# A change to a kernel

A Trainium2 kernel in raw Bass. Each change is traced through the code before it is run; then its result is given, and at the end why.

## The inputs

From the reference program:

~~~python
kernel_name = 'mk_metaformer_d1_conv_nhwc256_r2_9c6d52'
~~~

The reference program's inputs, by name, type and shape:

~~~text
x: float32 [1, 256, 64, 128]
L0_conv_protein_pair: float32 [1, 256, 256, 64]
L0_conv_compound_pair: float32 [1, 64, 64, 64]
L0_conv_z_mask: float32 [1, 256, 64, 1]
L0_conv_ln_w: float32 [128]
L0_conv_ln_b: float32 [128]
L0_conv_lnc_w: float32 [64]
L0_conv_lnc_b: float32 [64]
L0_conv_gate_w: float32 [128, 64]
L0_conv_gate_b: float32 [64]
L0_conv_lin_w: float32 [128, 64]
L0_conv_lin_b: float32 [64]
L0_conv_eg_w: float32 [128, 128]
L0_conv_eg_b: float32 [128]
L0_conv_as_w: float32 [64, 128]
L0_conv_as_b: float32 [128]
L0_ffn_Wr: float32 [128, 8]
L0_ffn_br: float32 [8]
L0_ffn_ln_g: float32 [8, 128]
L0_ffn_ln_b: float32 [8, 128]
L0_ffn_W1: float32 [8, 128, 512]
L0_ffn_b1: float32 [8, 512]
L0_ffn_W2: float32 [8, 512, 128]
L0_ffn_b2: float32 [8, 128]
~~~

## The kernel

This version passes the check below. Parts that the changes do not touch are left out, as marked.

~~~python
import numpy as np
import concourse.bass as bass
from concourse import mybir
from contextlib import ExitStack
f32 = mybir.dt.float32
bf16 = mybir.dt.bfloat16
ALU = mybir.AluOpType
ACT = mybir.ActivationFunctionType
AX = mybir.AxisListType
P = 128
NP, NC, E, C = 256, 64, 128, 64
IC = NP // P
TG = 4
GROUPS = IC * NC // TG
GH = GROUPS // IC
# ... lines 16 to 18 left out
NE, D, H = 8, 128, 512
HC = H // P
NL = NE - 1
NG = 2 * NL
N = NP * NC
RB = 2
TR = RB * P
CAP = N + TR
# ... lines 27 to 29 left out
ROWS = NL * CAP + TR
SCALE = 16.0
ROW = D + 8
# ... lines 33 to 43 stand in the diff
u32 = mybir.dt.uint32
def pipeline(eng, count, unroll, stages, depth=2, before=None, after=None):
    longest = max(max(lag) if isinstance(lag, tuple) else lag for lag, _ in stages)
    peel = -(-(longest + depth) // unroll)
    def step(n, u, top):
        for lag, stage in stages:
            if isinstance(lag, tuple):
                at_work = [not isinstance(n, int) or 0 <= n - l < top for l in lag]
                if any(at_work):
                    stage(n, u, at_work)
                continue
            if isinstance(n, int) and not 0 <= n - lag < top:
                continue
            stage(n - lag, (u - lag) % unroll)
    for n in range(peel * unroll):
        if before and n % unroll == 0:
            before(n)
        step(n, n % unroll, count)
    if after:
        assert after[0] >= count - 1
    with eng.Fori(peel, count // unroll) as t:
        if before:
            before(t * unroll)
        for u in range(unroll):
            step(t * unroll + u, u, count)
    if after and after[0] == count - 1:
        after[1]()
    for n in range(count, count + longest):
        if before and n % unroll == 0:
            before(n)
        step(n, n % unroll, count)
        if after and after[0] == n:
            after[1]()
def wait_reuse(eng, sem, n, depth, base=0):
    if isinstance(n, int) and n < depth:
        if base:
            eng.wait_ge(sem, base)
        return
    eng.wait_ge(sem, n + (base - depth + 1))
def two_lists(eng, stages, before=None):
# ... lines 84 to 103 left out
def build(nc, x, pp, cp, z_mask, ln_w, ln_b, lnc_w, lnc_b, gate_w, gate_b, lin_w, lin_b, eg_w, eg_b,
          as_w, as_b, Wr, br, ffn_g, ffn_b, W1, b1, W2, b2, out, g_dram, row_dram, row2_dram):
    with ExitStack() as ctx:
        def sb(name, shape, dt=f32):
            return ctx.enter_context(nc.sbuf_tensor(name, shape, dt))
# ... lines 109 to 112 left out
        AB = ABz[:, NC:NC + IC * C * NC].rearrange("p (h c j) -> p h c j", h=IC, c=C)
        ABT = sb("ABT", [P, C // 2, P])
        CPz = sb("CPz", [P, C, NC])
        B = sb("B", [P, NC, C])
        CPraw = B
# ... lines 118 to 140 stand in the diff
        xnm, xvv, xrs, xsh = (work[:, a:a + 64].rearrange("p (s t) -> p s t", s=4) for a in (5296, 5360, 5424, 5488))
        Mk = sb("Mk", [P, IC * NC])
        Wz = sb("Wz", [P, 2 * C + E])
        colv = sb("colv", [P, 8])
        asz = sb("asz", [P, 2, E])
        asr = AB[:, 0, 0:2, :].rearrange("p c j -> p (c j)")
        Wr_ident = sb("Wr_ident", [P, NE + P])
        Wrs = Wr_ident[:, 0:NE]
        ident = Wr_ident[:, NE:]
# ... lines 150 to 159 left out
        xk = ABTf[:, 0:2048].rearrange("p (s t e) -> p s t e", s=4, t=TG)
        L = work[:, 3072:3584].rearrange("p (j e) -> p j e", e=NE)
        M1, M2, S1, S2, DL, LT, PA, PB, PT, PID = range(10)
        idx = sb("idx", [P, NC], u32)
        tot = sb("tot", [P, NG], bf16)
        run = sb("run", [P, NG])
        IG = sb("IG", [P, NG])
# ... lines 167 to 171 left out
        tau = sb("tau", [P, 1])
        taui = work[:, 5608:5609].bitcast(i32)
        nti = work[:, 0:2 * NG].bitcast(i32).rearrange("p (v g) -> p v g", v=2)
# ... lines 175 to 186 stand in the diff
                self.oh = take(oh, NE * nj).rearrange("p (j e) -> p j e", e=NE)
                self.rank = take(rank, NG * nj).rearrange("p (g j) -> p g j", g=NG)
                self.ohp = take(ohp, NG * nj // 2).bitcast(bf16).rearrange("p (g j) -> p g j", g=NG)
# ... lines 190 to 195 stand in the diff
        W1s = flat[:, 8192:12288].rearrange("p (e h) -> p e h", e=NE)
        W2s = flat[:, 12288:16384].rearrange("p (e k d) -> p e k d", e=NE, k=HC)
        b1r = CPz[0:1, :, :].rearrange("p c j -> p (c j)")
        ABf = AB[:, :, :, :].rearrange("p h c j -> p (h c j)")
        b2s = ABf[0:1, 0:NE * D]
        b2p = ABf[0:1, 1024:2560].bitcast(bf16).rearrange("p (r n) -> p r n", r=3)
# ... lines 202 to 213 stand in the diff
        gbT = ABf[:, 3200:3216]
        Am = ABf[:, 3328:4352].rearrange("p (e m) -> p e m", e=NE)
        Hf = ABf[:, 0:2 * RB * H].rearrange("p (e q h) -> p e q h", e=2, q=2)
# ... lines 217 to 221 left out
        mean16 = ABf[0:1, 4352:4480]
        ps = [ctx.enter_context(nc.psum_tensor(f"ps{i}", [P, 512], f32)) for i in range(8)]
        S = {n: sem(n) for n in (
# ... lines 225 to 233 stand in the diff
        s = type("S", (), S)
        x_loaded = [sem(f"x_loaded{u}") for u in range(XS)]
        g_stored = [sem(f"g_stored{u}") for u in range(4)]
        g_loaded = [sem(f"g_loaded{u}") for u in range(4)]
        pp_loaded = [sem(f"pp_loaded{u}") for u in range(IC)]
        moved = [sem(f"moved{u}") for u in range(4)]
        scattered = sem("scattered")
        fw_loaded = sem("fw_loaded")
# ... lines 242 to 251 left out
        def _(sp):
# ... lines 253 to 257 left out
            def load_x(n, u):
# ... lines 259 to 265 left out
                if u % 4 == 0:
                    for q in range(2):
                        sp.dma_start(CPraw[q * C:(q + 1) * C, bass.ds(n * 2, 8), :],
                                     cpv[:, bass.ds(n * 2, 8), :]).then_inc(s.cp_loaded, 16)
            for n in range(GROUPS):
                load_x(n, n % XS)
            for h in range(IC):
                if h == 0:
                    for v in range(4):
                        sp.wait_ge(g_stored[v], 16 * (GROUPS // 4))
                else:
# ... lines 277 to 298 stand in the diff
                sp.dma_start(rows_of[NL * CAP:ROWS, :].rearrange("(p b) r -> p b r", b=RB), pad[:, :, 0:width]).then_inc(s.pads_out, 16)
            sp.wait_ge(s.cnt_done, 1)
            for v, (rows_of, width) in enumerate(lists):
                _, counts = nc.values_load_multi_w_load_instructions(nti[0:1, 1, v * NL:(v + 1) * NL], [mybir.EngineType.SP],
                                                                     min_val=0, max_val=N)
                for g in range(NL):
                    sp.dma_start(rows_of[bass.ds(counts[g] + g * CAP, TR), :].rearrange("(p b) r -> p b r", b=RB),
                                 pad[:, :, 0:width]).then_inc(s.pads_out, 16)
            sp.wait_ge(s.f_step, FSTEPS)
            for r in range(3):
                sp.dma_start(b2K[r:r + 1, :], b2p[:, r, :]).then_inc(s.b3f_dma, 16)
# ... lines 310 to 314 left out
            def load_tile(n, u, c, p):
# ... lines 316 to 321 left out
                rows_of, width = lists[p]
# ... lines 323 to 325 left out
        def _(pool):
# ... lines 327 to 337 left out
            pool.affine_select(out=ident[:, :], in_=ident[:, :], compare_op=ALU.not_equal, fill=1.0,
                               base=0, pattern=[[-1, P]], channel_multiplier=1).then_inc(s.p_setup, 1)
# ... lines 340 to 342 left out
            pool.affine_select(out=tri[:, :], in_=tri[:, :], compare_op=ALU.is_ge, fill=0.0,
                               base=-1, pattern=[[1, P]], channel_multiplier=-1).then_inc(s.p_setup, 1)
# ... lines 345 to 360 left out
            rs_x(0, 0)
            for n in range(GROUPS):
                if n % XB == 1 and n // XB + 1 < GROUPS // XB:
# ... lines 364 to 375 stand in the diff
                    if n >= 4:
                        pool.wait_ge(moved[n % 4], 16 * TG * (n // 4))
                    for j in range(TG * n, TG * (n + 1)):
                        pool.indirect_dma_start(row_dram, bass.IndirectOffsetOnAxis(ap=idx[:, j:j + 1], axis=0),
                                                rows[:, j, :], None).then_inc(moved[n % 4], 16)
                def set_keep(b):
                    pool.memset(choices[b].keep, 1.0).then_inc(s.keep_set, 1)
                    pool.wait_ge(s.keep_set, 2 * b + 1)
                    pool.memset(choices[b].keep[:, :, 0:1], 0.0).then_inc(s.keep_set, 1)
                def scatter(j0, j1):
                    for j in range(j0, j1):
# ... lines 387 to 394 stand in the diff
                        move_rows(g)
                    pool.wait_ge(s.blk_done, 2 * PAIRS)
                    set_keep(1)
                    set_keep(2)
# ... lines 399 to 413 stand in the diff
            last_row = pool.to_reg(ROWS - 1)
            def store_tile(n, u, c, p):
                pool.wait_ge(s.y_done, n + 1)
                pool.sem_inc(s.store_next, 1)
                for b in range(RB):
# ... lines 419 to 421 left out
                    else:
                        pool.indirect_dma_start(out_rows, bass.IndirectOffsetOnAxis(ap=Rw[:, u, b, TOK:TOK + 1].bitcast(u32), axis=0),
                                                Rw[:, u, b, 0:D], None, bounds_check=last_token, oob_is_err=False).then_inc(o_stored[u], 16)
# ... lines 425 to 428 left out
        def _(act):
            col = lambda a: a.rearrange("(p o) -> p o", o=1)
# ... lines 431 to 450 left out
            def norm_x(n, u):
# ... lines 452 to 455 left out
                for t in (2, 3):
                    c = u % XB * TG + t
                    i = act.activation(zh[:, u % 2, t, :], xr[:, u, t, :], ACT.Identity, bias=xsh[:, v, c:c + 1],
                                       scale=xrs[:, v, c:c + 1])
# ... lines 460 to 485 left out
            for h in range(IC):
                for m in range(C // 2 // 4):
                    act.wait_ge(s.abT_psum, h * 8 + m + 1)
# ... lines 489 to 495 stand in the diff
                                   ps[2 + m % 4][:, :].rearrange("p (c j) -> p c j", c=8), ACT.Copy).then_inc(s.blk_copied, 1)
                for q in range(PAIRS):
                    if q >= 4 or h:
                        act.wait_ge(s.blk_done, PAIRS * h + q - 3 if q >= 4 else PAIRS * h)
                    act.activation(ppc[:, q % 4, :, :, :], PPb[:, :, :].rearrange("p i (k c) -> p c k i", c=C)[:, 2 * q:2 * q + 2, :, :],
# ... lines 501 to 543 stand in the diff
                        a = act.activation(W2h[:, e, 0, :, :], W2s[:, e, :, :], ACT.Copy, scale=SCALE)
                    a.then_inc(s.w2_high, 1)
                    act.activation(mean16, meanw[0:1, :], ACT.Copy, scale=SCALE)
                    act.wait_ge(s.ft_setup, 1)
                    act.activation(gbT, ps[7][:, 0:2 * NE], ACT.Copy).then_inc(s.gb_kept, 1)
                    act.wait_ge(s.gb_kept, 1)
# ... lines 550 to 556 stand in the diff
            def xT_high(n, u, c, p):
                act.wait_ge(s.xT_psum, n + 1)
                act.activation(xTp[:, u % 5, 0, :], ps[u % 2][:, 0:TR], ACT.Copy).then_inc(s.xT_hi, 1)
# ... lines 560 to 572 left out
        def _(dve):
# ... lines 574 to 576 left out
            def stat_x(b):
                st, m = xstats, xmv
# ... lines 579 to 658 left out
            for q in range(2):
                lo, hi = q * C, (q + 1) * C
                dve.tensor_copy(CPz[lo:hi, q::2, :], CPraw[lo:hi, :, q::2].rearrange("k j c -> k c j")).then_inc(s.cp_done, 1)
            def choose(b):
                h, j0, j1 = BATCHES[b]
                nj, c = j1 - j0, choices[b]
                tails = [TAIL * b]
                def tail(i):
                    i.then_inc(s.tail, 1)
                    tails[0] += 1
                    dve.wait_ge(s.tail, tails[0])
# ... lines 670 to 680 stand in the diff
                    tail(dve.tensor_tensor(c.eqs, L[:, j0:j1, :], bc(c.m12[:, M1 + r, :]), ALU.is_equal))
                    tail(dve.tensor_tensor(c.eqs, c.eqs, k8, ALU.mult))
                    tail(dve.tensor_reduce(c.m12[:, S1 + r, :], c.eqs, AX.X, ALU.max))
# ... lines 684 to 695 left out
                for v, group in ((0, PT), (1, PID)):
                    i = dve.tensor_tensor(c.ohp[:, v * NL:(v + 1) * NL, :], c.m12[:, group, :].rearrange("p (o j) -> p o j", o=1).broadcast_to(lj),
                                          over(IG[:, v * NL:(v + 1) * NL], lj), ALU.is_equal)
                tail(i)
# ... lines 700 to 711 stand in the diff
                dve.tensor_copy(rows[:, j0:j1, TOK:TOK + 1].rearrange("p j o -> p (j o)").bitcast(i32), tokid[:, h, j0:j1])
                dve.tensor_tensor(run[:, :], run[:, :], ps[7][:, 64:64 + NG], ALU.add)
                tail(dve.tensor_tensor(c.base, c.base, ps[7][:, 0:NG], ALU.add))
                if b == len(BATCHES) - 1:
                    dve.tensor_copy(nti[:, 1, :], run[:, :]).then_inc(s.cnt_done, 1)
# ... lines 717 to 720 left out
                if h:
                    for u in range(4):
                        dve.wait_ge(moved[u], 16 * NC // 4)
# ... lines 724 to 726 left out
                dve.wait_ge(s.w_given, b + 1)
                dve.tensor_scalar(rows[:, j0:j1, WLO:WHI + 1], rows[:, j0:j1, WLO:WHI + 1], 1.0 / SCALE, None, ALU.mult).then_inc(s.tail_done, 1)
# ... lines 729 to 801 stand in the diff
                i.then_inc(s.table, 1)
                steps[0] += 1
                dve.wait_ge(s.table, steps[0])
# ... lines 805 to 878 left out
        def _(pe):
# ... lines 880 to 898 left out
            def proj(n, u):
                pe.wait_ge(s.zT_copied, n + 1)
                wait_reuse(pe, s.ab_done, n, 2)
                for t in range(TG):
                    o = ps[2 + 2 * (u % 2) + t // 2][:, (t % 2) * 256:(t % 2) * 256 + 256]
                    i = pe.matmul(o, zT[:, u % 2, t, :], Wz[:, :], start=True, stop=True)
                i.then_inc(s.proj_done, 1)
# ... lines 906 to 912 stand in the diff
                for m in range(C // 2 // 4):
                    if h:
# ... lines 915 to 917 left out
                    if m < 2 and h:
                        pe.wait_ge(s.bT_copied, GH * h)
                    for a in range(4):
# ... lines 921 to 928 stand in the diff
                def beside_zeros(k, c, d):
                    at = NC + (k * C + c) * NC
# ... lines 931 to 933 left out
                for m in range(8):
                    if m >= 4:
                        pe.wait_ge(s.blk_copied, 8 * h + m - 3)
                    elif h:
                        pe.wait_ge(s.as_mul, GH * h)
                        pe.wait_ge(s.x1T_copied, GH * h)
                    for a in range(0, 8, 2):
# ... lines 941 to 943 left out
                        pe.wait_ge(s.pp_copied, PAIRS * h + c // 2 + 1)
                        for d in range(2):
# ... lines 946 to 997 stand in the diff
            def xT(n, u, c, p):
                if p:
# ... lines 1000 to 1062 left out
~~~

## The check

Each version is built for the chip and then run in the instruction-level simulator with its race detector on. The run must end, and the outputs must be finite and agree with the reference within bounds. A version can fail by a data race, a semaphore race, a deadlock, NaN or inf, wrong values, a read of memory that it has not written, or a refusal by the build. The simulator fills memory that was never written with NaN and refuses most reads of bytes that still belong to an earlier tile.

## Change 1, to the kernel above

~~~diff
--- before.py
+++ after.py
@@ -33,11 +33,11 @@
 R1, RS, SH, WLO, WHI, TOK, POS = range(D, D + 7)
 XN = ROW
 ROW2 = ROW + D
-X1LAG = 4
-STEPS = GH + X1LAG
-SPLIT = 28
+HEAD = 4
+SPLIT = 32
 BATCHES = ((0, 0, NC), (1, 0, SPLIT), (1, SPLIT, NC))
-AHEAD = 7
+AHEAD = 10
+MAGIC = float(0x5F3759DF)
 BIG = 3.0e38
 f16 = mybir.dt.float16
 i32 = mybir.dt.int32
@@ -118,23 +118,17 @@
         rows = sb("rows", [P, NC, ROW])
         xr = rows[:, :, :].rearrange("p j r -> p (j r)")[:, 0:XS * TG * E].rearrange("p (s t e) -> p s t e", s=XS, t=TG)
         work = sb("work", [P, 5632])
+        bh = work[:, 0:512].rearrange("p (s e) -> p s e", s=2)
+        bT = work[:, 1024:1536].rearrange("p (s e) -> p s e", s=2)
+        bst = work[:, 512:896].rearrange("p (j v) -> p j v", v=6)
+        x1st = work[:, 1536:1920].rearrange("p (j v) -> p j v", v=6)
         zh = work[:, 0:1024].rearrange("p (s t e) -> p s t e", s=2, t=TG)
         zT = work[:, 1024:2048].rearrange("p (s t e) -> p s t e", s=2, t=TG)
         ppc = work[:, 0:2048].rearrange("p (s d k i) -> p s d k i", s=4, d=2, k=IC)
         x1T = work[:, 2048:3072].rearrange("p (s t e) -> p s t e", s=2, t=TG)
         sg = work[:, 2048:5120].rearrange("p (s t w) -> p s t w", s=4, t=TG)
         gr = work[:, 3584:5632].rearrange("p (s t e) -> p s t e", s=4, t=TG)
-        stats_ = sb("stats", [P, 96])
-        mv_ = sb("mv", [P, 80])
-        vv_ = sb("vv", [P, 24])
-        rs_ = sb("rs", [P, 24])
-        shift_ = sb("shift", [P, 8])
-        stats2 = stats_[:, :].rearrange("p (s t v) -> p s t v", s=2, t=2 * TG)
-        mv2 = mv_[:, :].rearrange("p (s v t) -> p s v t", s=2, v=5)
-        vv2, rs2 = (a[:, :].rearrange("p (s t) -> p s t", s=2) for a in (vv_, rs_))
-        shift2 = shift_[:, :].rearrange("p (s t) -> p s t", s=2)
-        rsm_ = sb("rsm", [P, 8])
-        rsm2 = rsm_[:, :].rearrange("p (s t) -> p s t", s=2)
+        bsc = sb("bsc", [P, 2, NC])
         half = sb("half", [P, XB * TG])
         xstats = work[:, 5120:5216].rearrange("p (t v) -> p t v", t=XB * TG)
         xmv = work[:, 5216:5296].rearrange("p (v t) -> p v t", v=5)
@@ -175,12 +169,13 @@
         ntf = work[:, 64:64 + 8 * NG].rearrange("p (v g) -> p v g", v=8)
         Q = work[:, 320:328]
         gbM = sb("gbM", [2 * NE, 2 * NE])
-        TAIL, FSTEPS = 25, 16
+        STATS = 16
+        TAIL, FSTEPS = STATS + 23, 16
         EL = 4
         first_row = work[0:1, 512:512 + 2 * TP].bitcast(i32)
         experts = work[0:1, 768:768 + EL + 2 * TP + RING].bitcast(i32)
         class Choice:
-            def __init__(self, space, nj, eqs, oh, rank, ohp, keep, m12, base):
+            def __init__(self, space, nj, eqs, oh, rank, ohp, keep, m12, base, stat):
                 def take(start, size):
                     return space[:, start:start + size]
                 self.eqs = take(eqs, NE * nj).rearrange("p (j e) -> p j e", e=NE)
@@ -190,6 +185,7 @@
                 self.keep = take(keep, NG * nj // 2).bitcast(bf16).rearrange("p (g j) -> p g j", g=NG)
                 self.m12 = take(m12, 10 * nj).rearrange("p (v j) -> p v j", v=10)
                 self.base = take(base, NG)
+                self.stat = take(stat, 11 * nj)
         flat = PPb[:, :, :].rearrange("p a b -> p (a b)")
         W1h = flat[:, 0:4096].bitcast(f16).rearrange("p (e r h) -> p e r h", e=NE, r=2)
         W2h = flat[:, 4096:8192].bitcast(f16).rearrange("p (e r k d) -> p e r k d", e=NE, r=2, k=HC)
@@ -202,12 +198,15 @@
         b2K = ABf[:, 2560:3072].bitcast(bf16)
         nk = NG * SPLIT // 2
         at = 4480 + 2 * NE * SPLIT
-        choices = [Choice(work, NC, 2048, 2560, 2048, 2944, 4224, 3584, 4672),
-                   Choice(ABf, SPLIT, 4480, 4480 + NE * SPLIT, at, at + 2 * nk, at + 3 * nk, at + 4 * nk, at + 4 * nk + 10 * SPLIT),
-                   Choice(work, NC - SPLIT, 0, 512, 1024, 2816, 3712, 4608, 5376)]
-        at += 4 * nk + 10 * SPLIT + NG
+        choices = [Choice(work, NC, 2048, 2560, 2048, 2944, 4224, 3584, 4672, 4704),
+                   Choice(ABf, SPLIT, 4480, 4480 + NE * SPLIT, at, at + 2 * nk, at + 3 * nk, at + 4 * nk, at + 4 * nk + 10 * SPLIT,
+                          at + 4 * nk + 10 * SPLIT + NG),
+                   Choice(work, NC - SPLIT, 0, 512, 1024, 2816, 3712, 4608, 5376, 3584)]
+        at += 4 * nk + 21 * SPLIT + NG
         choices[2].keep = ABf[:, at:at + NG * (NC - SPLIT) // 2].bitcast(bf16).rearrange("p (g j) -> p g j", g=NG)
         at += NG * (NC - SPLIT) // 2
+        choices[2].stat = ABf[:, at:at + 11 * (NC - SPLIT)]
+        at += 11 * (NC - SPLIT)
         pad = ABf[:, at:at + RB * ROW2].rearrange("p (b r) -> p b r", b=RB)
         assert at + RB * ROW2 <= IC * C * NC
         gbn = ABf[0:2 * NE, 3072:3200]
@@ -225,9 +224,9 @@
             "w_loaded u_loaded v_setup p_setup t_setup cp_loaded cp_done "
             "x_normP x_normA norm_step x_shift x_prod x_stat x_aggr x_var x_rs zT_psum zT_copied proj_done sig_done ab_done "
             "abT_psum abT_copied pp_copied blk_done blk_copied "
-            "stat_done aggr w_var var_done rs_done b_step b_ready b_norm bT_psum bT_copied as_done as_mul x1_done "
-            "x1T_psum x1T_copied x1_kept logit_psum logit_done "
-            "rs_kept tail w_given rank_psum keep_set tail_done "
+            "b_step b_ready b_norm bT_psum bT_copied as_done as_mul x1_done x1_stat "
+            "x1T_psum x1T_copied logit_psum logit_done "
+            "tail w_given rank_psum keep_set tail_done "
             "table Q_done tbl_psum cnt_done tbl_done pads_out pad_set "
             "gbM_step f_step ft_setup gb_kept am_done w1_high w2_high b3f_dma "
             "store_next xn_done xT_psum xT_hi xT_lo y_psum y_done".split())}
@@ -277,22 +276,22 @@
                     sp.wait_ge(s.tail_done, 1)
                 sp.wait_ge(s.blk_done, PAIRS * (h + 1))
                 def load_gates(n, u):
-                    wait_reuse(sp, s.x1_kept, n, 4, GH * h)
-                    wait_reuse(sp, s.x1T_psum, n, 4, GH * h)
+                    wait_reuse(sp, s.x1_done, n, 4, GH * h)
                     sp.dma_start(gr[:, u, :, :].rearrange("p t e -> p (t e)"),
                                  g4[:, bass.ds(n + GH * h, 1), :].rearrange("p a q -> p (a q)")).then_inc(g_loaded[u], 16)
                     sp.dma_start(xk[:, u, :, :].rearrange("p t e -> p (t e)"),
                                  xg[h:h + 1, :, bass.ds(n, 1), :].rearrange("h p n q -> p (h n q)")).then_inc(g_loaded[u], 16)
-                def next_half(n, u):
+                for n in range(GH):
+                    load_gates(n, n % 4)
                     if h == 0:
                         pp_piece(1, n)
-                pipeline(sp, GH, 4, [(0, load_gates), (0, next_half)], depth=4)
-            sp.dma_start(W1s, W1.rearrange("e d h -> d e h")).then_inc(fw_loaded, 16)
-            sp.dma_start(W2s, W2.rearrange("e (k p) d -> p e k d", p=P)).then_inc(fw_loaded, 16)
-            sp.dma_start(b1r, b1.rearrange("(o e) d -> o (e d)", o=1)).then_inc(fw_loaded, 16)
-            sp.dma_start(gbn[0:NE, :], ffn_g).then_inc(fw_loaded, 16)
-            sp.dma_start(gbn[NE:, :], ffn_b).then_inc(fw_loaded, 16)
-            sp.dma_start(b2s, b2.rearrange("(o e) d -> o (e d)", o=1)).then_inc(fw_loaded, 16)
+                    if h == 1 and n == GH // 2:
+                        sp.dma_start(W1s, W1.rearrange("e d h -> d e h")).then_inc(fw_loaded, 16)
+                        sp.dma_start(W2s, W2.rearrange("e (k p) d -> p e k d", p=P)).then_inc(fw_loaded, 16)
+                        sp.dma_start(b1r, b1.rearrange("(o e) d -> o (e d)", o=1)).then_inc(fw_loaded, 16)
+                        sp.dma_start(gbn[0:NE, :], ffn_g).then_inc(fw_loaded, 16)
+                        sp.dma_start(gbn[NE:, :], ffn_b).then_inc(fw_loaded, 16)
+                        sp.dma_start(b2s, b2.rearrange("(o e) d -> o (e d)", o=1)).then_inc(fw_loaded, 16)
             sp.wait_ge(s.pad_set, 2)
             lists = ((row_dram, ROW), (row2_dram, ROW2))
             for rows_of, width in lists:
@@ -364,12 +363,6 @@
                     rs_x(n // XB + 1, n // XB + 1)
                 norm_x(n, n % XS)
             for h in range(IC):
-                def power(i, u, at_work):
-                    lo, hi = 0 if at_work[0] else TG, 3 * TG if at_work[1] else TG
-                    pool.wait_ge(s.var_done, i + (1 + STEPS * h))
-                    if not isinstance(i, int) or i < GH + 2:
-                        wait_reuse(pool, s.b_norm, i, 2, GH * h)
-                    pool.tensor_tensor(rs2[:, u % 2, lo:hi], vv2[:, u % 2, lo:hi], half[:, 0:hi - lo], ALU.pow).then_inc(s.rs_done, 1)
                 def move_rows(n):
                     if n == 0:
                         pool.wait_ge(s.tail_done, 1)
@@ -387,8 +380,7 @@
                         pool.indirect_dma_start(row_dram, bass.IndirectOffsetOnAxis(ap=idx[:, j:j + 1], axis=0),
                                                 rows[:, j, :], None).then_inc(scattered, 16)
                 if h == 0:
-                    pipeline(pool, GH, 2, [((0, X1LAG), power)])
-                    pool.wait_ge(s.tail, 12)
+                    pool.wait_ge(s.tail, 1)
                     set_keep(0)
                 else:
                     for g in range(AHEAD):
@@ -399,15 +391,10 @@
                     pool.memset(pad[:, :, :], 0.0).then_inc(s.pad_set, 1)
                     pool.wait_ge(s.pad_set, 1)
                     pool.memset(pad[:, :, TOK:POS + 1].bitcast(i32), 1 << 20).then_inc(s.pad_set, 1)
-                    for i in range(STEPS):
-                        power(i, i % 2, [i < GH, i >= X1LAG])
-                        if i % 2 == 0 and AHEAD + i // 2 < GH:
-                            move_rows(AHEAD + i // 2)
-                        if i == GH:
-                            pool.wait_ge(s.tail_done, 2)
-                        if i >= GH:
-                            scatter(TG * (i - GH), TG * (i - GH + 1))
-                    scatter(TG * X1LAG, SPLIT)
+                    for g in range(AHEAD, GH):
+                        move_rows(g)
+                    pool.wait_ge(s.tail_done, 2)
+                    scatter(0, SPLIT)
                     pool.wait_ge(s.tail_done, 3)
                     scatter(SPLIT, NC)
             last_token = pool.to_reg(N - 1)
@@ -489,7 +476,16 @@
                     act.activation(ABT[:, 4 * m:4 * m + 4, :].rearrange("p a i -> p (a i)"), ps[m % 2][:, :], ACT.Copy).then_inc(s.abT_copied, 1)
                 if h == 0:
                     act.wait_ge(s.cp_done, 2)
+                def weights(b):
+                    _, j0, j1 = BATCHES[b]
+                    act.wait_ge(s.tail, TAIL * b + STATS + 15)
+                    for col, scale in ((WLO, 1.0), (WHI, -1.0)):
+                        a = act.activation(rows[:, j0:j1, col:col + 1].rearrange("p j o -> p (j o)"), choices[b].m12[:, DL, :],
+                                           ACT.Sigmoid, scale=scale)
+                    a.then_inc(s.w_given, 1)
                 act.wait_ge(pp_loaded[h], 16 * 16)
+                if h:
+                    act.wait_ge(s.tail, 1)
                 def blk_copy(m):
                     act.wait_ge(s.blk_done, PAIRS * h + 4 * m + 4)
                     act.activation(B[:, :, 8 * m:8 * m + 8].rearrange("p j c -> p c j"),
@@ -501,43 +497,40 @@
                                    ACT.Copy).then_inc(s.pp_copied, 1)
                     if q >= 6 and q % 4 == 2:
                         blk_copy(q // 4 - 1)
+                        if h and q == 10:
+                            weights(0)
                 blk_copy(PAIRS // 4 - 1)
-                def await_norm(n, u):
-                    act.wait_ge(s.b_ready, n + (1 + GH * h))
-                    wait_reuse(act, s.bT_psum, n, 2, GH * h)
-                def bT_copy(n, u):
-                    act.wait_ge(s.bT_psum, n + (1 + GH * h))
-                    wait_reuse(act, s.as_done, n, 2, GH * h)
-                    act.activation(zT[:, u % 2, 0:2, :].rearrange("p t e -> p (t e)"), ps[u % 2][:, 0:256], ACT.Copy).then_inc(s.bT_copied, 1)
-                def norm_b(n, u):
-                    w = u % 2
+                g0 = GH * h
+                def norm_b(n):
+                    act.wait_ge(s.b_ready, 2 * h + (1 if n < HEAD else 2))
+                    wait_reuse(act, s.bT_psum, n, 2, g0)
                     for t in range(TG):
-                        i = act.activation(zh[:, w, 0:2, :].rearrange("p a e -> p (a e)")[:, t * C:(t + 1) * C],
-                                           B[:, bass.ds(n * TG + t, 1), :].rearrange("p a c -> p (a c)"), ACT.Identity,
-                                           bias=shift2[:, w, t:t + 1], scale=rsm2[:, w, t:t + 1])
+                        j = n * TG + t
+                        i = act.activation(bh[:, n % 2, t * C:(t + 1) * C], B[:, j, :], ACT.Identity, bias=bsc[:, 1, j:j + 1], scale=bsc[:, 0, j:j + 1])
                     i.then_inc(s.b_norm, 1)
-                def await_logit(n, u):
-                    act.wait_ge(s.logit_psum, n + (1 + GH * h))
-                def x1T_copy(n, u):
-                    act.wait_ge(s.x1T_psum, n + (1 + GH * h))
-                    wait_reuse(act, s.logit_psum, n, 2, GH * h)
-                    if h:
-                        act.wait_ge(moved[u], (n // 4) * (16 * TG) + 16 * TG)
-                    act.activation(x1T[:, u % 2, :, :].rearrange("p t e -> p (t e)"), ps[4 + u % 2][:, :], ACT.Copy).then_inc(s.x1T_copied, 1)
-                    act.activation(rows[:, bass.ds(n * TG, TG), 0:D], gr[:, u, :, :], ACT.Copy).then_inc(s.x1_kept, 1)
-                def logit_copy(n, u):
-                    act.activation(L[:, bass.ds(n * TG, TG), :], ps[6][:, :].rearrange("p (t e) -> p t e", t=TG)[:, :, 0:NE],
+                def bT_copy(n):
+                    act.wait_ge(s.bT_psum, n + (1 + g0))
+                    wait_reuse(act, s.as_done, n, 2, g0)
+                    act.activation(bT[:, n % 2, :], ps[n % 2][:, 0:256], ACT.Copy).then_inc(s.bT_copied, 1)
+                def x1T_copy(n):
+                    act.wait_ge(s.x1T_psum, n + (1 + g0))
+                    wait_reuse(act, s.logit_psum, n, 2, g0)
+                    act.activation(x1T[:, n % 2, :, :].rearrange("p t e -> p (t e)"), ps[4 + n % 2][:, :], ACT.Copy).then_inc(s.x1T_copied, 1)
+                def logit_copy(n):
+                    act.wait_ge(s.logit_psum, n + (1 + g0))
+                    act.activation(L[:, n * TG:(n + 1) * TG, :], ps[6][:, :].rearrange("p (t e) -> p t e", t=TG)[:, :, 0:NE],
                                    ACT.Copy).then_inc(s.logit_done, 1)
-                def weights(b):
-                    _, j0, j1 = BATCHES[b]
-                    act.wait_ge(s.tail, TAIL * b + 15)
-                    for col, scale in ((WLO, 1.0), (WHI, -1.0)):
-                        a = act.activation(rows[:, j0:j1, col:col + 1].rearrange("p j o -> p (j o)"), choices[b].m12[:, DL, :],
-                                           ACT.Sigmoid, scale=scale)
-                    a.then_inc(s.w_given, 1)
-                pipeline(act, GH, 4, [(0, await_norm), (1, bT_copy), (0, norm_b),
-                                      (6, await_logit), (4, x1T_copy), (6, logit_copy)],
-                         after=(GH - 1, lambda: weights(1)) if h else None)
+                for t in range(GH + 4):
+                    if t < GH:
+                        norm_b(t)
+                    if 0 <= t - 1 < GH:
+                        bT_copy(t - 1)
+                    if 0 <= t - 3 < GH:
+                        x1T_copy(t - 3)
+                    if 0 <= t - 4:
+                        logit_copy(t - 4)
+                    if h and t == SPLIT // TG + 5:
+                        weights(1)
                 if h:
                     act.wait_ge(fw_loaded, 16 * 6)
                     for e in range(NE):
@@ -550,7 +543,7 @@
                     for e in range(NE):
                         a = act.activation(Am[:, e, :], ident[:, :], ACT.Identity, bias=gbT[:, NE + e:NE + e + 1], scale=gbT[:, e:e + 1])
                     a.then_inc(s.am_done, 1)
-                weights(2 * h)
+                    weights(2)
             for e in range(NE):
                 act.wait_ge(s.ft_setup, e + 2)
                 act.activation(W1h[:, e, 0, :], ps[e % 4][:, :], ACT.Copy).then_inc(s.w1_high, 1)
@@ -670,11 +663,32 @@
                 over = lambda a, shape: a.rearrange("p (t o) -> p t o", o=1).broadcast_to(shape)
                 k8 = K8[:, :].rearrange("p (o e) -> p o e", o=1).broadcast_to([P, nj, NE])
                 bc = lambda a: over(a, [P, nj, NE])
+                dve.wait_ge(s.x1_stat, GH * h + j1 // TG)
+                sc = c.stat[:, 0:3 * nj].rearrange("p (v j) -> p v j", v=3)
+                v, y, hv, sq = (c.stat[:, a * nj:(a + 2) * nj].rearrange("p (v j) -> p v j", v=2) for a in (3, 5, 7, 9))
+                st = x1st[:, j0:j1, :]
+                dve.tensor_tensor(sc[:, 0, :], st[:, :, 1], st[:, :, 4], ALU.add)
+                dve.tensor_tensor(sc[:, 1, :], st[:, :, 1], st[:, :, 4], ALU.subtract)
+                tail(dve.tensor_tensor(sc[:, 2, :], st[:, :, 2], st[:, :, 5], ALU.add))
+                dve.tensor_scalar(sc[:, 0, :], sc[:, 0, :], -0.5, None, ALU.mult)
+                tail(dve.tensor_tensor(sc[:, 1, :], sc[:, 1, :], sc[:, 1, :], ALU.mult))
+                tail(dve.scalar_tensor_tensor(sc[:, 2, :], sc[:, 1, :], D / 4.0, sc[:, 2, :], ALU.mult, ALU.add))
+                dve.tensor_scalar(v[:, 0, :], sc[:, 2, :], 1.0 / D, 1e-5, ALU.mult, ALU.add)
+                tail(dve.tensor_scalar(v[:, 1, :], sc[:, 2, :], (1.0 + 1e-5) / D, 1e-10, ALU.mult, ALU.add))
+                dve.tensor_scalar(hv, v, -0.5, None, ALU.mult)
+                tail(dve.tensor_scalar(y.bitcast(i32), v.bitcast(i32), 1, None, ALU.arith_shift_right))
+                tail(dve.tensor_scalar(y.bitcast(i32), y.bitcast(i32), -1.0, MAGIC, ALU.mult, ALU.add))
+                for _ in range(3):
+                    tail(dve.tensor_tensor(sq, y, y, ALU.mult))
+                    tail(dve.tensor_tensor(sq, sq, hv, ALU.mult))
+                    tail(dve.scalar_tensor_tensor(y, sq, 1.5, y, ALU.add, ALU.mult))
+                sh, dv = (rows[:, j0:j1, q:q + 1].rearrange("p j o -> p (j o)") for q in (SH, RS))
+                dve.tensor_scalar(dv, y[:, 1, :], 1.0, None, ALU.mult)
+                tail(dve.tensor_tensor(sc[:, 0, :], sc[:, 0, :], y[:, 1, :], ALU.mult))
+                assert tails[0] == TAIL * b + STATS
+                dve.tensor_scalar(sh, sc[:, 0, :], 1.0, None, ALU.add)
                 dve.wait_ge(s.logit_done, GH * h + j1 // TG)
-                dve.wait_ge(s.x1T_copied, GH * h + j1 // TG)
-                dve.wait_ge(s.x1_kept, GH * h + j1 // TG)
-                dve.wait_ge(s.rs_kept, GH * h + j1 // TG)
-                tail(dve.tensor_tensor(L[:, j0:j1, :], L[:, j0:j1, :], bc(rows[:, j0:j1, R1:R1 + 1].rearrange("p j o -> p (j o)")), ALU.mult))
+                tail(dve.tensor_tensor(L[:, j0:j1, :], L[:, j0:j1, :], bc(y[:, 0, :]), ALU.mult))
                 tail(dve.tensor_tensor(L[:, j0:j1, :], L[:, j0:j1, :], brb[:, :].rearrange("p (o e) -> p o e", o=1).broadcast_to([P, nj, NE]), ALU.add))
                 for r in range(2):
                     tail(dve.tensor_reduce(c.m12[:, M1 + r, :], L[:, j0:j1, :], AX.X, ALU.max))
@@ -700,12 +714,9 @@
                 dve.wait_ge(s.keep_set, 2 * b + 2)
                 fl = lambda a: a.rearrange("p g j -> p (g j)")
                 tail(dve.tensor_tensor_scan(fl(c.rank), fl(c.keep), fl(c.ohp), 0.0, ALU.mult, ALU.add))
+                dve.tensor_scalar(c.base, IG[:, :], float(CAP), -1.0, ALU.mult, ALU.add)
                 tail(dve.tensor_copy(tot[:, :], c.rank[:, :, nj - 1:nj].rearrange("p g o -> p (g o)")))
-                dve.tensor_scalar(c.base, IG[:, :], float(CAP), -1.0, ALU.mult, ALU.add)
-                sh, dv = (rows[:, j0:j1, q:q + 1].rearrange("p j o -> p (j o)") for q in (SH, RS))
-                tail(dve.tensor_tensor(sh, sh, dv, ALU.mult))
                 dve.tensor_tensor(c.base, c.base, run[:, :], ALU.add)
-                tail(dve.tensor_scalar(sh, sh, -1.0, 1.0, ALU.mult, ALU.add))
                 dve.wait_ge(s.rank_psum, b + 1)
                 if h == 0:
                     dve.memset(rows[:, :, POS + 1:], 0.0)
@@ -729,73 +740,64 @@
             for h in range(IC):
                 dve.wait_ge(s.blk_copied, 8 * h + 8)
                 g0 = GH * h
-                def statistics(i, u, at_work):
-                    w = u % 2
-                    lo, hi = 0 if at_work[0] else TG, 2 * TG if at_work[1] else TG
-                    if at_work[0]:
-                        for t in range(TG):
-                            b = dve.bn_stats(stats2[:, w, t, :], B[:, bass.ds(i * TG + t, 1), :].rearrange("p a c -> p (a c)"))
-                    if at_work[1]:
-                        dve.wait_ge(s.x1_done, i + (1 + g0 - X1LAG))
-                        for t in range(TG):
-                            b = dve.bn_stats(stats2[:, w, TG + t, :], gr[:, (u - X1LAG) % 4, t, :])
-                    b.then_inc(s.stat_done, 1)
-                    if not isinstance(i, int) or 2 <= i < GH + 2:
-                        dve.wait_ge(s.b_ready, i + (g0 - 1))
-                    if not isinstance(i, int) or i >= X1LAG + 2:
-                        dve.wait_ge(s.rs_kept, i + (g0 - X1LAG - 1))
-                    dve.wait_ge(s.stat_done, i + (1 + STEPS * h))
-                    st, m = stats2[:, w, lo:hi, :], mv2[:, w, :, lo:hi]
-                    dve.tensor_tensor(m[:, 1, :], st[:, :, 1], st[:, :, 4], ALU.add)
-                    dve.tensor_tensor(m[:, 2, :], st[:, :, 1], st[:, :, 4], ALU.subtract)
-                    dve.tensor_tensor(m[:, 4, :], st[:, :, 2], st[:, :, 5], ALU.add).then_inc(s.aggr, 1)
-                    dve.wait_ge(s.aggr, i * 2 + (1 + 2 * STEPS * h))
-                    dve.tensor_scalar(m[:, 0, :], m[:, 1, :], 0.5, None, ALU.mult)
-                    dve.tensor_tensor(m[:, 3, :], m[:, 2, :], m[:, 2, :], ALU.mult).then_inc(s.aggr, 1)
-                    dve.wait_ge(s.aggr, i * 2 + (2 + 2 * STEPS * h))
-                    m = mv2[:, w, :, :]
-                    for at, part, width in ((at_work[0], slice(0, TG), C), (at_work[1], slice(TG, 2 * TG), D)):
-                        if at:
-                            a = dve.scalar_tensor_tensor(m[:, 1, part], m[:, 3, part], width / 4.0, m[:, 4, part], ALU.mult, ALU.add)
-                    a.then_inc(s.w_var, 1)
-                    dve.wait_ge(s.w_var, i + (1 + STEPS * h))
-                    if at_work[0]:
-                        a = dve.tensor_scalar(vv2[:, w, 0:TG], m[:, 1, 0:TG], 1.0 / C, 1e-5, ALU.mult, ALU.add)
-                    if at_work[1]:
-                        dve.tensor_scalar(vv2[:, w, TG:2 * TG], m[:, 1, TG:], 1.0 / D, 1e-5, ALU.mult, ALU.add)
-                        a = dve.tensor_scalar(vv2[:, w, 2 * TG:], m[:, 1, TG:], (1.0 + 1e-5) / D, 1e-10, ALU.mult, ALU.add)
-                    a.then_inc(s.var_done, 1)
-                def deviations(i, u, at_work):
-                    w = (u - 1) % 2
-                    dve.wait_ge(s.rs_done, i + STEPS * h)
-                    if at_work[1] and h:
-                        dve.wait_ge(moved[(u - X1LAG - 1) % 4], (i - X1LAG - 1) // 4 * (16 * TG) + 16 * TG)
-                    if at_work[1]:
-                        at = bass.ds((i - X1LAG - 1) * TG, TG)
-                        dve.tensor_scalar(rows[:, at, R1:RS + 1].rearrange("p t v -> p v t"),
-                                          rs2[:, w, TG:].rearrange("p (v t) -> p v t", v=2), 1.0, None, ALU.mult)
-                        dve.tensor_scalar(rows[:, at, SH:SH + 1].rearrange("p t o -> p (t o)"), mv2[:, w, 0, TG:], 1.0, None,
-                                          ALU.mult).then_inc(s.rs_kept, 1)
-                    if at_work[0]:
-                        if not isinstance(i, int) or i >= 3:
-                            dve.wait_ge(s.b_norm, i + (g0 - 2))
-                        elif h:
-                            dve.wait_ge(s.b_norm, g0)
-                        mask = Mk[:, bass.ds((i - 1) * TG + GH * TG * h, TG)]
-                        dve.tensor_tensor(rsm2[:, w, :], rs2[:, w, 0:TG], mask, ALU.mult).then_inc(s.b_step, 1)
-                        dve.wait_ge(s.b_step, (i - 1) * 2 + (1 + 2 * GH * h))
-                        dve.scalar_tensor_tensor(shift2[:, w, :], mv2[:, w, 0, 0:TG], -1.0, rsm2[:, w, :], ALU.mult, ALU.mult).then_inc(s.b_step, 1)
-                        dve.wait_ge(s.b_step, (i - 1) * 2 + (2 + 2 * GH * h))
-                        dve.tensor_tensor(shift2[:, w, :], shift2[:, w, :], mask, ALU.add).then_inc(s.b_ready, 1)
-                def gate_b(n, u4):
+                steps = [0]
+                def bstep(i):
+                    i.then_inc(s.b_step, 1)
+                    steps[0] += 1
+                    dve.wait_ge(s.b_step, steps[0] + h * 2 * 18)
+                def stat_b(j0, j1):
+                    for j in range(j0, j1):
+                        i = dve.bn_stats(bst[:, j, :], B[:, j, :])
+                    return i
+                def scale_b(j0, j1, i):
+                    nj = j1 - j0
+                    st = bst[:, j0:j1, :]
+                    m1, m2, m4, y = (work[:, a:a + nj] for a in (896, 960, 1920, 1984))
+                    hv, sq = (work[:, a:a + nj] for a in (512, 560))
+                    mask = Mk[:, GH * TG * h + j0:GH * TG * h + j1]
+                    bstep(i)
+                    dve.tensor_tensor(m1, st[:, :, 1], st[:, :, 4], ALU.add)
+                    dve.tensor_tensor(m2, st[:, :, 1], st[:, :, 4], ALU.subtract)
+                    bstep(dve.tensor_tensor(m4, st[:, :, 2], st[:, :, 5], ALU.add))
+                    dve.tensor_scalar(m1, m1, -0.5, None, ALU.mult)
+                    bstep(dve.tensor_tensor(m2, m2, m2, ALU.mult))
+                    bstep(dve.scalar_tensor_tensor(m4, m2, C / 4.0, m4, ALU.mult, ALU.add))
+                    bstep(dve.tensor_scalar(m4, m4, 1.0 / C, 1e-5, ALU.mult, ALU.add))
+                    dve.tensor_scalar(hv, m4, -0.5, None, ALU.mult)
+                    bstep(dve.tensor_scalar(y.bitcast(i32), m4.bitcast(i32), 1, None, ALU.arith_shift_right))
+                    bstep(dve.tensor_scalar(y.bitcast(i32), y.bitcast(i32), -1.0, MAGIC, ALU.mult, ALU.add))
+                    for _ in range(3):
+                        bstep(dve.tensor_tensor(sq, y, y, ALU.mult))
+                        bstep(dve.tensor_tensor(sq, sq, hv, ALU.mult))
+                        bstep(dve.scalar_tensor_tensor(y, sq, 1.5, y, ALU.add, ALU.mult))
+                    bstep(dve.tensor_tensor(bsc[:, 0, j0:j1], y, mask, ALU.mult))
+                    bstep(dve.tensor_tensor(m1, m1, bsc[:, 0, j0:j1], ALU.mult))
+                    dve.tensor_tensor(bsc[:, 1, j0:j1], m1, mask, ALU.add).then_inc(s.b_ready, 1)
+                def gate_b(n):
                     dve.wait_ge(s.as_done, n + (1 + g0))
-                    dve.wait_ge(g_loaded[u4], (n // 4) * 32 + (32 + 32 * 4 * h))
-                    v = ps[2 + u4 % 2][:, :].rearrange("p (t e) -> p t e", t=TG)
-                    dve.tensor_tensor(gr[:, u4, :, :], v, gr[:, u4, :, :], ALU.mult).then_inc(s.as_mul, 1)
+                    dve.wait_ge(g_loaded[n % 4], (n // 4) * 32 + (32 + 32 * 4 * h))
+                    v = ps[2 + n % 2][:, :].rearrange("p (t e) -> p t e", t=TG)
+                    dve.tensor_tensor(gr[:, n % 4, :, :], v, gr[:, n % 4, :, :], ALU.mult).then_inc(s.as_mul, 1)
+                    if h:
+                        dve.wait_ge(moved[n % 4], (n // 4) * (16 * TG) + 16 * TG)
                     dve.wait_ge(s.as_mul, n + (1 + g0))
-                    dve.tensor_tensor(gr[:, u4, :, :], gr[:, u4, :, :], xk[:, u4, :, :], ALU.add).then_inc(s.x1_done, 1)
-                pipeline(dve, GH, 4, [(X1LAG, gate_b), ((0, X1LAG), statistics), ((1, X1LAG + 1), deviations)],
-                         after=(GH, lambda: choose(1)) if h else None)
+                    dve.tensor_tensor(rows[:, n * TG:(n + 1) * TG, 0:D], gr[:, n % 4, :, :], xk[:, n % 4, :, :], ALU.add).then_inc(s.x1_done, 1)
+                    dve.wait_ge(s.x1_done, n + (1 + g0))
+                    for t in range(TG):
+                        i = dve.bn_stats(x1st[:, n * TG + t, :], rows[:, n * TG + t, 0:D])
+                    i.then_inc(s.x1_stat, 1)
+                if h:
+                    dve.wait_ge(s.b_norm, GH)
+                scale_b(0, HEAD * TG, stat_b(0, HEAD * TG))
+                stat_b(16, 32)
+                gate_b(0)
+                stat_b(32, 48)
+                gate_b(1)
+                scale_b(HEAD * TG, NC, stat_b(48, NC))
+                for n in range(2, GH):
+                    gate_b(n)
+                    if h and n == SPLIT // TG + 2:
+                        choose(1)
                 choose(2 * h)
             steps = [0]
             def step(i):
@@ -906,7 +908,7 @@
             pipeline(pe, GROUPS, 4, [(0, zT_x), (1, proj)])
             pe.wait_ge(s.ab_done, GROUPS)
             def ranks(b):
-                pe.wait_ge(s.tail, TAIL * b + 18)
+                pe.wait_ge(s.tail, TAIL * b + STATS + 18)
                 pe.matmul(ps[7][:, 0:NG], tri[:, :], tot[:, :], start=True, stop=True)
                 pe.matmul(ps[7][:, 64:64 + NG], allone[:, :], tot[:, :], start=True, stop=True).then_inc(s.rank_psum, 1)
             for h in range(IC):
@@ -921,8 +923,6 @@
                         c = 2 * (4 * m + a)
                         i = pe.transpose(ps[m % 2][:, a * P:(a + 1) * P], AB[:, h, c:c + 2, :].rearrange("p c j -> p (c j)"), ident[:, :])
                     i.then_inc(s.abT_psum, 1)
-                if h:
-                    ranks(0)
                 pe.wait_ge(s.abT_copied, h * 8 + 8)
                 pe.wait_ge(s.cp_done, 2)
                 whole = NC + IC * C * NC + NC
@@ -946,52 +946,66 @@
                             for k in range(IC):
                                 i = pe.matmul(o, ppc[:, c // 2 % 4, d, k, :], beside_zeros(k, c + d, d), start=False, stop=(d == 1 and k == IC - 1))
                         i.then_inc(s.blk_done, 1)
+                    if h and m == 1:
+                        ranks(0)
                 pe.wait_ge(s.blk_copied, 8 * h + 8)
                 g0 = GH * h
-                def bT(n, u):
+                def b_trans(n):
                     pe.wait_ge(s.b_norm, n + (1 + g0))
                     wait_reuse(pe, s.bT_copied, n, 2, g0)
                     for a in range(2):
-                        i = pe.transpose(ps[u % 2][:, a * P:(a + 1) * P], zh[:, u % 2, a, :], ident[:, :])
+                        i = pe.transpose(ps[n % 2][:, a * P:(a + 1) * P], bh[:, n % 2, a * P:(a + 1) * P], ident[:, :])
                     i.then_inc(s.bT_psum, 1)
-                def as_mm(n, u):
+                def as_mm(n):
                     pe.wait_ge(s.bT_copied, n + (1 + g0))
-                    if not (isinstance(n, int) and n < 2):
+                    if n >= 2:
                         pe.wait_ge(s.as_mul, n + (g0 - 1))
                     for a in range(2):
-                        o = ps[2 + u % 2][:, a * 256:(a + 1) * 256]
-                        i = pe.matmul(o, zT[:, u % 2, a, :], asz[:, :, :].rearrange("p a e -> p (a e)"), start=True, stop=True)
+                        o = ps[2 + n % 2][:, a * 256:(a + 1) * 256]
+                        i = pe.matmul(o, bT[:, n % 2, a * P:(a + 1) * P], asz[:, :, :].rearrange("p a e -> p (a e)"), start=True, stop=True)
                     i.then_inc(s.as_done, 1)
-                def x1T_mm(n, u):
+                def x1T_mm(n):
                     pe.wait_ge(s.x1_done, n + (1 + g0))
                     wait_reuse(pe, s.x1T_copied, n, 2, g0)
                     for t in range(TG):
-                        i = pe.transpose(ps[4 + u % 2][:, t * P:(t + 1) * P], gr[:, u, t, :], ident[:, :])
+                        i = pe.transpose(ps[4 + n % 2][:, t * P:(t + 1) * P], rows[:, n * TG + t, 0:D], ident[:, :])
                     i.then_inc(s.x1T_psum, 1)
-                def logit(n, u):
+                def logit(n):
                     pe.wait_ge(s.x1T_copied, n + (1 + g0))
                     wait_reuse(pe, s.logit_done, n, 1, g0)
                     for t in range(TG):
-                        i = pe.matmul(ps[6][:, t * P:(t + 1) * P], x1T[:, u % 2, t, :], Wr_ident[:, 0:P], start=True, stop=True)
+                        i = pe.matmul(ps[6][:, t * P:(t + 1) * P], x1T[:, n % 2, t, :], Wr_ident[:, 0:P], start=True, stop=True)
                     i.then_inc(s.logit_psum, 1)
-                pipeline(pe, GH, 4, [(0, bT), (1, as_mm), (3, x1T_mm), (5, logit)],
-                         after=(GH - 1, lambda: ranks(1)) if h else None)
+                for t in range(GH + 4):
+                    if t < GH:
+                        b_trans(t)
+                    if 0 <= t - 1 < GH:
+                        as_mm(t - 1)
+                    if 0 <= t - 3 < GH:
+                        x1T_mm(t - 3)
+                    if 0 <= t - 4:
+                        logit(t - 4)
+                    if h and t == SPLIT // TG + 5:
+                        ranks(1)
                 if h:
                     pe.wait_ge(fw_loaded, 16 * 6)
                     pe.matmul(ps[7][:, 0:2 * NE], gbn, gbM[:, :], start=True, stop=True).then_inc(s.ft_setup, 1)
                     pe.wait_ge(s.gb_kept, 1)
                 if h:
                     ranks(2)
+            def fold(e):
+                pe.matmul(ps[e % 4][:, :], Am[:, e, :], W1s[:, e, :], start=True, stop=False)
+                pe.matmul(ps[e % 4][:, :], mean16, b1r[:, e * H:(e + 1) * H], start=False, stop=True).then_inc(s.ft_setup, 1)
+            pe.wait_ge(s.am_done, 1)
+            for e in range(4):
+                fold(e)
             pe.wait_ge(s.Q_done, 1)
             for k in range(4):
                 i = pe.matmul(ps[6][0:1, k * P:(k + 1) * P], Q[:, k:k + 1], ident[:, :], start=True, stop=True)
             i.then_inc(s.tbl_psum, 1)
-            pe.wait_ge(s.am_done, 1)
-            for e in range(NE):
-                if e >= 4:
-                    pe.wait_ge(s.f_step, 2 + e - 4)
-                pe.matmul(ps[e % 4][:, :], Am[:, e, :], W1s[:, e, :], start=True, stop=False)
-                pe.matmul(ps[e % 4][:, :], mean16, b1r[:, e * H:(e + 1) * H], start=False, stop=True).then_inc(s.ft_setup, 1)
+            for e in range(4, NE):
+                pe.wait_ge(s.f_step, 2 + e - 4)
+                fold(e)
             pe.wait_ge(s.f_step, FSTEPS)
             pe.wait_ge(s.b3f_dma, 48)
             pe.wait_ge(s.tbl_done, 1)
~~~

### Trace

1. The hunks in order:
- Constants: `SPLIT = 32`, `AHEAD = 10`, `HEAD`, `MAGIC`; `X1LAG` and `STEPS` go.
- SBUF: `bh`, `bT`, `bst`, `x1st` are views of `work`; `bsc` is new; six small tensors go.
- `TAIL = STATS + 23` = 39; `Choice` gains `stat`; `ABf` offsets move.
- Semaphores: `x1_stat` is added; `x1_kept`, `rs_kept`, `aggr`, `var_done`, `rs_done` and others go.
- SP: `load_gates` is unrolled; weight loads move to h=1, n=8.
- Pool: `power` goes; moves and scatters are regrouped.
- Activation: loops unrolled, `weights` moved, the copy into `rows` dropped.
- Vector: `choose` computes the x1 statistics in a batch; two tails and the `R1` write go; `stat_b`, `scale_b` and `gate_b` are rewritten.
- PE: unrolled loops, `ranks` placement, `fold` before the table matmuls.

2. Layout of `work`: bh 0:512, bst 512:896, m1 896:960, m2 960:1024, bT 1024:1536, x1st 1536:1920, m4 1920:1984, y 1984:2048, x1T from 2048. `hv` (512 on) and `sq` (560 on) lie over bst. In the first call nj=16, and st is read before hv is written. In the second, nj=48 gives hv 512:560 and sq 560:608, while bst for j≥16 starts at 608. No live statistic is lost.

3. Layout of `ABf`: at=4992, nk=224. choices[1] has keep 5664:5888, m12 5888:6208, base 6208:6222, stat 6222:6574. `at` becomes 6574; choices[2].keep 6574:6798, stat 6798:7150, pad 7150:7678, below 8192. choices[0].stat is work 4704:5408, over gr slots whose readers finished before `x1_stat` reached 16. Closed.

4. Does h=1's ppc (work 0:2048) overwrite x1st of h=0? `act.wait_ge(s.tail, 1)` comes first. Tail 1 is on the third operation that reads st, and no later one reads st. It also follows all of `x1_stat`, so B, bh and bT are finished. Closed.

5. b_step: one for i, then m4, m2, m4, m4, y, y make 7; the loop adds 9 (16); two more make 18. Two calls per half match `h * 2 * 18`. `b_ready` gives 2h+1 and 2h+2, which `norm_b` awaits for n<4 and n≥4.

6. Arithmetic: y starts as MAGIC − (v>>1). The fp32 ALU rounds the low bits, harmless to a seed. Three Newton steps `(sq + 1.5) * y` with hv = −0.5v converge. sc0 = −mean gives SH = 1 − mean·RS, as the two removed lines did. L is scaled by y[:,0], the former R1. Values agree.

7. Deadlock around choose(0)? Vector reaches tail 31 and 34 without PE's or Activation's work of h=1. PE runs h=1 pairs up to m=1, then `ranks(0)`. Activation at q=10 needs blk_done 32+7, and `blk_copy(1)` needs 32+8, both delivered before `ranks(0)`. No cycle.

8. choose(1) follows gate_b(10). It needs logit(7), issued at t=11. `ranks(1)` at t=13 follows as_mm(12), needing 11 as_mul of this half, and x1T_mm(10), needing 11 x1_done; gate_b(0..10) gives both. Activation reaches weights(1) at t=13 likewise. b_ready 2 follows gate_b(1), whose as_mm(1) uses groups below 4. No cycle.

9. Are rows overwritten while being moved in h=1? `gate_b` waits `moved[n % 4]` for 64(n//4)+64 before it writes; choose(1) touches groups 0..7 only and choose(2) 8..15, all past that wait. SP's weight loads come after `blk_done` has reached 2·PAIRS, so conv reads of PPb, CPz and AB are complete. Closed.

10. Tail counts inside choose: the statistics use 1 (sc2), 2, 3, 4, 5, 6, nine more to 15, then 16, as the assert says. The old 25 less the two removed tails is 23, so TAIL = 39 holds.

11. What did those two removed tails order? The old sequence was base = IG·CAP−1; `tail(sh*dv)`; base += run; `tail(sh = 1 - ...)`; wait rank_psum; later base += ps7. The last tail came after `base += run` on the Vector queue and was awaited before the final read of base. The new sequence is:
`dve.tensor_scalar(c.base, IG[:, :], ...)`
`tail(dve.tensor_copy(tot[:, :], ...))`
`dve.tensor_tensor(c.base, c.base, run[:, :], ALU.add)`
`dve.wait_ge(s.rank_psum, b + 1)`
then the memset (h=0), the TOK copy, `run += ps[7]`, and `tail(dve.tensor_tensor(c.base, c.base, ps[7][:, 0:NG], ALU.add))`.
The first base write is covered by the tot tail. The second, `base + run`, has no increment and no tail after it before base is read again.

12. Does the rank_psum wait cover it? PE's `ranks(b)` waits `TAIL * b + STATS + 18`. It reads tot, so that count is the tot copy's tail, which precedes `base + run`. PE can therefore raise rank_psum while `base + run` is unfinished, and the wait proves nothing about it. The line numbers run on from the memset to the TOK copy, so no hidden line sits between.

13. Does Vector queue order close it? The Trainium skill's VectorE page says a DRAIN does not make a same-engine read-after-write safe and calls for a semaphore. It also reports that one intervening operation removed the stale read on silicon, which is a timing observation. No semaphore edge orders the write of c.base with its later read and rewrite, and a race detector judges that edge. The same applies to `run`, read by that operation and overwritten by `run += ps[7]`. The rest of the printed choose code puts a tail between each dependent pair.

14. R1 column: `rows[..., R1]` lost its writer, yet `indirect_dma_start(row_dram, ..., rows[:, j, :])` reads all 136 columns. xr cannot span all 64·136 columns; with XS=16 it ends at 8192, while j=60 has R1 at 8288. The memset covers only `POS + 1:`. Unless an omitted line fills it, moves of j≥60 read unwritten bytes. This happens after tail_done 1, later than step 11.

15. Ranking: the unordered `c.base` write and read in choose(0) is met first and exists on every schedule. The unwritten R1 column would come later and depends partly on omitted lines. The forecast is a data race on Vector, with a modest chance that the detector trusts queue order there.

Verdict before the run: it fails with a data race (chance of passing: 10 in 100).

### Result

The version failed with a data race.

~~~text
RaceCondition: Single-core race (core 0)
READ(work) without proper synchronization with prior op WRITE(work) which is DVE instruction #602, but this READ is only synchronized with DVE instructions through #601.
Prior Instruction I-4726 : DVE TensorTensor wait:S[tail]>=34 out=[dt.float32@work_set+4672:[[5632, 128], [1, 14]]] in=[dt.float32@work_set+4672:[[5632, 128], [1, 14]], dt.float32@run_set:[[14, 128], [1, 14]]] op=AluOpType.add 
Current Instruction I-4731 : DVE TensorTensor out=[dt.float32@work_set+4672:[[5632, 128], [1, 14]]] in=[dt.float32@work_set+4672:[[5632, 128], [1, 14]], dt.float32@ps7_set:[[512, 128], [1, 14]]] op=AluOpType.add  update:S[tail]++1
~~~

## Trying a fix

Step 11 found it: I-4726 (DVE #602) is `base + run` in choose(0) at work 4672, and I-4731 is the later ps7 add. The wait on tail 34 precedes #602. Step 14's missing R1 writer is also mended.

~~~diff
--- before.py
+++ after.py
@@ -714,10 +714,11 @@
                 dve.wait_ge(s.keep_set, 2 * b + 2)
                 fl = lambda a: a.rearrange("p g j -> p (g j)")
+                dve.tensor_scalar(c.base, IG[:, :], float(CAP), -1.0, ALU.mult, ALU.add)
                 tail(dve.tensor_tensor_scan(fl(c.rank), fl(c.keep), fl(c.ohp), 0.0, ALU.mult, ALU.add))
-                dve.tensor_scalar(c.base, IG[:, :], float(CAP), -1.0, ALU.mult, ALU.add)
+                dve.tensor_tensor(c.base, c.base, run[:, :], ALU.add)
                 tail(dve.tensor_copy(tot[:, :], c.rank[:, :, nj - 1:nj].rearrange("p g o -> p (g o)")))
-                dve.tensor_tensor(c.base, c.base, run[:, :], ALU.add)
                 dve.wait_ge(s.rank_psum, b + 1)
                 if h == 0:
+                    dve.memset(rows[:, :, R1:R1 + 1], 0.0)
                     dve.memset(rows[:, :, POS + 1:], 0.0)
                 dve.tensor_copy(rows[:, j0:j1, TOK:TOK + 1].rearrange("p j o -> p (j o)").bitcast(i32), tokid[:, h, j0:j1])
~~~

The scan's tail now follows the first base write and the tot tail follows `base + run`, so both are awaited before the ps7 adds to base and run. No tail is added, so TAIL and the counts at STATS + 15 and STATS + 18 hold. The R1 memset comes before tail_done, as its neighbour does. What remains is a fault later in the unrolled schedule that the early stop hid. Chance of passing: 80 in 100.

The patched version passed the check.

The run confirms that the reordered lines satisfy the detector and that the unchanged tail counts build and end; it was not run on a chip. The patch cures the fault without a new wait. `base + run` now comes before the `tot` tail that lets PE start `ranks(b)`. The `R1` memset guesses, from step 14, that no left-out line writes that column; no run tested that hunk alone.

## Why change 1 failed

What decides the case is the rule of the Trainium skill's VectorE page, which the detector also applies: a same-engine read-after-write on Vector with no explicit drain between needs a semaphore. Before the change, the awaited `tail(dve.tensor_scalar(sh, sh, -1.0, 1.0, ...))` gave that order to `base + run`. The page also measured that one intervening DVE op removes the stale read; here a memset, a copy and the `run` update intervene, so harm on a chip is unclear (not run).

The trace in hindsight. The forecast before the first run was right, and by the right cause. Steps 11 and 12 decided it, and step 13 settled the remaining question as the checker does: DVE queue order is not enough.

One side remark of step 13 is not borne out. It said that the same applies to `run`, read by the untailed add and overwritten by `run += ps[7]`. That overwrite is issued before the read of `c.base` that the message names, and the detector did not report it, so the reported fault is the read after the write of `c.base` alone.

Step 14 guessed `XS=16`, whose line is left out. Its arithmetic holds under that guess: 60·136 + 128 = 8288, past 8192. The patched version adds `dve.memset(rows[:, :, R1:R1 + 1], 0.0)`, so `R1` has a writer there. The failing run stopped earlier, and no run went without the memset past that point, so it is not shown whether the missing writer alone would have failed. The failing run did not test the deadlock argument of step 8; the patched version ran to its end with the same printed schedule of `ranks` and `weights`, which agrees with steps 7 and 8.

To carry over. When a change deletes Vector instructions that carried an awaited increment, list every unsignalled read and write issued before them and check that some later awaited increment or an explicit drain on that engine still covers each write before its next read or rewrite and each read before its overwrite; a wait on another engine's semaphore helps only if that engine first waited, directly or through other engines, for an increment that covers the access, on that instruction itself or on a later instruction of the same queue.
